# A change to a kernel

A Trainium2 kernel in raw Bass. Each change is traced through the code before it is run; then its result is given, and at the end why.

## The inputs

From the reference program:

~~~python
kernel_name = 'mk_decoder_preln_d1_seqx_r8_6e700e'
~~~

The reference program's inputs, by name, type and shape:

~~~text
x: float32 [2, 512, 128]
ctx_768: float32 [2, 77, 96]
L0_attn_W_qkv: float32 [384, 128]
L0_attn_W_o: float32 [128, 128]
L0_xattn_Wq: float32 [128, 128]
L0_xattn_bq: float32 [128]
L0_xattn_Wk: float32 [96, 128]
L0_xattn_bk: float32 [128]
L0_xattn_Wv: float32 [96, 128]
L0_xattn_bv: float32 [128]
L0_xattn_W1: float32 [128, 256]
L0_xattn_b1: float32 [256]
L0_xattn_W2: float32 [256, 128]
L0_xattn_b2: float32 [128]
L0_ffn_gate_w: float32 [128, 8]
L0_ffn_w1: float32 [8, 128, 512]
L0_ffn_w2: float32 [8, 512, 128]
~~~

## The kernel

This version passes the check below. Parts that the changes do not touch are left out, as marked.

~~~python
from contextlib import ExitStack
import numpy as np
import concourse.bass as bass
from concourse import mybir
F32 = mybir.dt.float32
BF16 = mybir.dt.bfloat16
F32R = mybir.dt.float32r
ALU = mybir.AluOpType
ACT = mybir.ActivationFunctionType
AX = mybir.AxisListType
P = 128
B, S, C, H = 2, 512, 128, 16
HD = C // H
NT = S // P
M, CT = 77, 96
MP = 80
E, CAP, FF = 8, 2 * S // 8, 512
NC = FF // P
G = 4
NG = H // G
SCALE = float(np.float32(HD ** -0.5))
EPS = 1e-5
PARTS = 3
SLOT_ROWS = PARTS * PARTS * HD
ALIBI = SLOT_ROWS
MAXROW = P - 2
VW = 32
def max_units(kind):
    if kind == "cross":
        return [(t, tuple(range(G)), M) for t in range(NT)]
    return ([(3, (h,), 4 * P) for h in range(G)] + [(2, (h,), 3 * P) for h in range(G)]
            + [(1, (0, 1), 2 * P), (1, (2, 3), 2 * P), (0, (0, 1, 2, 3), P)])
def exp_units(kind):
    if kind == "cross":
        return [(S * h, S, [(h, 0, 0, 0)]) for h in range(G)]
    units = []
    for a in (0, 2):
        for h in (a, a + 1):
            units.append((2 * S * h, S, [(h, 0, 0, 0)]))
            units.append((2 * S * h + S, S, [(h, 1, 0, 1), (h, 3, 3 * P, 3)]))
        units.append((2 * S * G + S * (a // 2), S, [(a, 2, 0, 2), (a + 1, 2, 2 * P, 2)]))
    return units
def together(*streams):
    clocks, places, merged = [0.0] * len(streams), [0] * len(streams), []
    while any(p < len(st) for p, st in zip(places, streams)):
        _, i = min((c, i) for i, c in enumerate(clocks) if places[i] < len(streams[i]))
        weight, entry = streams[i][places[i]]
        merged.append((weight, entry))
        clocks[i] += weight
        places[i] += 1
    return merged
def schedule():
    def maxima(n):
        return [(0.6, ("max", n, i)) for i in range(len(max_units(KIND(n))))] + [(1.0, ("negmax", n)), (0, ("negrow", n))]
    def finish(n):
        return [(0.9, ("values", n, j)) for j in range(NT if KIND(n) == "self" else 1)] \
            + [(0.6, ("values_out", n)), (1.2, ("output", n))]
    def step(n, ahead=()):
        entries = []
        add = entries.append
        exp = [("scores", n, i) for i in range(len(exp_units(KIND(n))))]
        mx = [("max", m, i) for m in ahead for i in range(len(max_units(KIND(m))))]
        n_slots = max(len(exp), len(mx))
        chunks = [entry for _, entry in finish(n - 1)] if n not in FIRST else []
        for i in range(n_slots):
            if i < len(exp):
                add((W_SLOT, exp[i]))
            for _ in range(-(-len(mx) // (n_slots - i))):
                add((0 if i < len(exp) else W_SLOT, mx.pop(0)))
                m, last = entries[-1][1][1:]
                if last == len(max_units(KIND(m))) - 1:
                    add((0, ("negmax", m)))
                    pending.append((m, i))
            if pending and (pending[0][1] + 2 == i or pending[0][1] > i >= 1):
                add((0, ("negrow", pending.pop(0)[0])))
            if chunks and i >= (3 if n_slots > 6 else 1):
                add((0, chunks.pop(0)))
        entries.extend((W_SLOT / 2, c) for c in chunks)
        return entries
    pending = []
    W_SLOT = 0.85
    def tail(b):
        return [(1.6, ("onT", b)), (2.4, ("residual", b)), (2.0, ("norm", b)), (1.8, ("xnT", 1, b)), (4, ("q2", b))]
    def mlp(b):
        return [(1.6, ("onT", B + b)), (1.8, ("hidden", b, 0)), (1.8, ("hidden", b, 1)), (3.4, ("mlp", b)),
                (2.0, ("norm", B + b)), (1.8, ("xnT", 2, b)), (2.2, ("gate", b)), (1.2, ("probs", b)),
                (1.5, ("choice", b))]
    def selection(b):
        return [(1.4, ("top", b, r)) for r in range(ROUNDS)] + [(1.6, ("slots", b)), (1, ("slotsT", b))]
    def experts(b):
        first, last = b * E, (b + 1) * E
        entries = [("choose", first), ("gather", first), ("turn", first), ("choose", first + 1)]
        for k in range(first, last):
            entries.append(("experts_hidden", k))
            if k + 1 < last:
                entries.append(("gather", k + 1))
            if k > first:
                entries.append(("combine", k - 1))
            entries.append(("experts_out", k))
            if k + 1 < last:
                entries.append(("turn", k + 1))
            if k + 2 < last:
                entries.append(("choose", k + 2))
        entries += [("combine", last - 1), ("finish", b)]
        return [(W_EXPERT / 6, entry) for entry in entries]
    W_EXPERT = 4.0
    order = maxima(0) + maxima(1)
    order += step(0, [2]) + step(1, [3]) + step(2, [4]) + step(3, [5]) + step(4, [6])
    order += together(step(5, [7]) + step(6) + step(7, [8, 9]), tail(0))
    order += step(8, [10])
    order += together(step(9, [11]) + step(10) + step(11) + finish(11), tail(1))
    order += together(maxima(12) + maxima(13) + step(12, [14]) + step(13, [15]) + step(14) + step(15) + finish(15)
                      + mlp(1), mlp(0) + selection(0))
    order += together(experts(0), selection(1))
    order += experts(1)
    return [entry for _, entry in order]
GROUPS = [("self", b, g) for b in range(B) for g in range(NG)] + [("cross", b, g) for b in range(B) for g in range(NG)]
NGR = len(GROUPS)
ROUNDS = CAP // 8
FIRST = (0, 12)
def KIND(n):
    return GROUPS[n][0]
MX_FIRST, ST_FIRST = [0], [0]
for _kind, _, _ in GROUPS:
    MX_FIRST.append(MX_FIRST[-1] + len(max_units(_kind)))
    ST_FIRST.append(ST_FIRST[-1] + len(exp_units(_kind)))
def play(handlers):
    for what, *args in schedule():
        if what in handlers:
            handlers[what](*args)
def decoder_block(nc, x, first, ctxw, late, rows, k_fixed, q_fixed, k2_fixed, mw1, mw2, out):
    MXB, STB = 3, 3
    ctx = ExitStack()
    with ctx:
        def sb(name, shape, dt=F32):
            return ctx.enter_context(nc.sbuf_tensor(name, shape, dt))
        def sem(name):
            return ctx.enter_context(nc.semaphore(name))
        def cut(tile, *widths):
            at, res = 0, []
            for w in widths:
                res.append(tile[:, at:at + w])
                at += w
            return res
        ps = [ctx.enter_context(nc.psum_tensor(f"bank{i}", [P, 512], F32)) for i in range(8)]
        mx_banks = [ps[2], ps[3], ps[6]]
# ... lines 147 to 158 left out
        wqkvT_sb, ident_sb = cut(first_sb, 3 * C, C)
        ctxw_sb = sb("ctxw_sb", [CT, 2 * C + B * MP])
        wk_sb, wv_sb, ctxT_sb = cut(ctxw_sb, C, C, B * MP)
        late_sb = sb("late_sb", [P, 7 * C + 4 + E])
        woT_sb, wq_sb, w1_sb, w2_sb, iota_sb, b1_sb, bq_sb, bk_sb, gw_sb = cut(late_sb, C, C, 2 * C, 2 * C, C, 2, 1, 1, E)
        rows_sb = sb("rows_sb", [P, 2 * C])
        bv_sb, b2_sb = rows_sb[0:M, 0:C], rows_sb[:, C:2 * C]
        identb = sb("identb", [P, P], BF16)
        maskb = sb("maskb", [P, P], BF16)
        full = [sb(f"full{i}", [P, S]) for i in range(2)]
        rest = [sb(f"rest{i}", [P, S]) for i in range(2)]
        qparts = [sb(f"qparts{i}", [P, PARTS, S], BF16) for i in range(2)]
        kparts = [sb(f"kparts{i}", [P, PARTS, S], BF16) for i in range(2)]
        Qs = [sb(f"Qs{b}", [P, H, S], BF16) for b in range(B)]
        Ks = [sb(f"Ks{b}", [P, H, S], BF16) for b in range(B)]
        K2s = sb("K2s", [P, H, B * MP], BF16)
        Vs = [sb(f"Vs{b}", [P, NT, H, VW]) for b in range(B)]
        V2s = sb("V2s", [M, B, H, VW])
        prob = [sb(f"prob{i}", [P, 5 * 2 * S]) for i in range(2)]
        nmax = [sb(f"nmax{i}", [P, NT, G]) for i in range(2)]
        nmp = [sb(f"nmp{i}", [P, NT, 2, G], BF16) for i in range(2)]
        nmT = [sb(f"nmT{i}", [2 * G, S], BF16) for i in range(2)]
        oT = [sb(f"oT{i}", [P, S]) for i in range(2)]
        rden = sb("rden", [P, NT, G])
        on = [sb(f"on{b}", [P, NT, C]) for b in range(B)]
        onT = sb("onT", [P, S])
        mw1_sb = Ks[0][:].rearrange("p h s -> p (h s)").bitcast(F32).rearrange("p (e f) -> p e f", e=E)
        mw2_sb = Ks[1][:].rearrange("p h s -> p (h s)").bitcast(F32).rearrange("p (e c n) -> p e c n", e=E, c=NC)
        q32 = [Qs[b][:].rearrange("p h s -> p (h s)").bitcast(F32) for b in range(B)]
        h1 = [q32[b][:, 0:2 * S].rearrange("p (j s) -> p j s", j=2) for b in range(B)]
        work, sel, slot = ([q32[b][0:E, i * S:(i + 1) * S] for b in range(B)] for i in (2, 3, 4))
# ... lines 190 to 203 left out
        q_scr = [nc.dram_tensor(f"q_scr{i}", (PARTS, HD * H, S), BF16, kind="Internal").ap() for i in range(2 * B)]
        k_scr = [nc.dram_tensor(f"k_scr{b}", (PARTS, HD * H, S), BF16, kind="Internal").ap() for b in range(B)]
        k2_scr = nc.dram_tensor("k2_scr", (PARTS, HD * H, B * MP), BF16, kind="Internal").ap()
# ... lines 207 to 209 left out
        s_late = sem("s_late")
        s_moew = sem("s_moew")
        s_const = sem("s_const")
        s_fixed = [sem(f"s_fixed{b}") for b in range(B)]
        s_fixed2 = sem("s_fixed2")
        s_vpad = sem("s_vpad")
        s_dve = sem("s_dve")
# ... lines 217 to 220 left out
        s_xn = sem("s_xn")
        s_xnTp = sem("s_xnTp")
        s_xnT = sem("s_xnT")
        s_qp = sem("s_qp")
        s_kp = sem("s_kp")
        s_vp = sem("s_vp")
        s_qfull = sem("s_qfull")
        s_kfull = sem("s_kfull")
        s_qparts = sem("s_qparts")
        s_kparts = sem("s_kparts")
        s_qscr = sem("s_qscr")
        s_kscr = sem("s_kscr")
        s_qstack = [sem(f"s_qstack{i}") for i in range(2 * B)]
        s_kstack = [sem(f"s_kstack{i}") for i in range(B + 1)]
        s_v = sem("s_v")
        s_v2 = sem("s_v2")
        s_mx = sem("s_mx")
        s_mxfree = sem("s_mxfree")
        s_nmp = sem("s_nmp")
        s_nmTp = sem("s_nmTp")
        s_nmT = sem("s_nmT")
        s_nmrow = [sem(f"s_nmrow{i}") for i in range(2)]
        s_st = sem("s_st")
        s_exp = sem("s_exp")
# ... lines 245 to 279 left out
        s_out = sem("s_out")
        q_banks, k_banks, v_banks = (ps[4], ps[7]), (ps[5], ps[0], ps[5]), (ps[6], ps[1], ps[6])
        block = ctx.enter_context(nc.Block())
        @block.sync
        def _(sp):
            def stack_q(i, b):
                sp.wait_ge(s_qparts, i + 1)
                sp.dma_start(q_scr[i].rearrange("p c s -> c p s"), qparts[i % 2][:]).then_inc(s_qscr, 16)
                sp.wait_ge(s_qscr, 16 * (i + 1))
                rows = PARTS * HD
                if i >= B:
                    sp.wait_ge(s_st, ST_FIRST[NG * (b + 1)])
                for p in range(PARTS):
                    src = q_scr[i][p].rearrange("(d h) s -> d (h s)", d=HD).unsqueeze(0).to_broadcast([PARTS, HD, H * S])
                    sp.dma_start(Qs[b][rows * p:rows * p + rows].rearrange("p h s -> p (h s)"), src)\
                        .then_inc(s_qstack[i], 16)
            def stack_k(i, tile, scr, buf, width):
                sp.wait_ge(s_kparts, i + 1)
                sp.dma_start(scr.rearrange("p c s -> c p s"), buf[:, :, 0:width]).then_inc(s_kscr, 16)
                sp.wait_ge(s_kscr, 16 * (i + 1))
                rows = PARTS * HD
                src = scr.rearrange("p (d h) s -> (p d) (h s)", d=HD)
                for r in range(PARTS):
                    sp.dma_start(tile[rows * r:rows * r + rows].rearrange("p h s -> p (h s)"), src)\
                        .then_inc(s_kstack[i], 16)
            xv = x.rearrange("b (t p) c -> p b t c", p=P)
            sp.dma_start(x_sb[:, 0], xv[:, 0]).then_inc(s_x[0], 16)
            sp.dma_start(first_sb[:], first).then_inc(s_first, 16)
            sp.dma_start(x_sb[:, 1], xv[:, 1]).then_inc(s_x[1], 16)
            sp.dma_start(ctxw_sb[:], ctxw).then_inc(s_ctxw, 16)
            sp.dma_start(Ks[0][SLOT_ROWS:P], k_fixed).then_inc(s_fixed[0], 16)
            sp.dma_start(Qs[0][SLOT_ROWS:P], q_fixed).then_inc(s_fixed[0], 16)
            sp.dma_start(late_sb[:], late).then_inc(s_late, 16)
            sp.dma_start(rows_sb[:], rows.partition_broadcast(P)).then_inc(s_late, 16)
            stack_q(0, 0)
            stack_k(0, Ks[0], k_scr[0], kparts[0], S)
            sp.dma_start(Ks[1][SLOT_ROWS:P], k_fixed).then_inc(s_fixed[1], 16)
            sp.dma_start(Qs[1][SLOT_ROWS:P], q_fixed).then_inc(s_fixed[1], 16)
            stack_q(1, 1)
            stack_k(1, Ks[1], k_scr[1], kparts[1], S)
            sp.dma_start(K2s[SLOT_ROWS:P], k2_fixed).then_inc(s_fixed2, 16)
            stack_k(2, K2s, k2_scr, kparts[0], B * MP)
            def negmax(n):
                kind, b, g = GROUPS[n]
                sp.wait_ge(s_nmT, n + 1)
                sp.dma_start(Qs[b][MAXROW:P, G * g:G * g + G], nmT[n % 2][:]).then_inc(s_nmrow[n % 2], 16)
                if n == B * NG:
                    sp.wait_ge(s_st, ST_FIRST[B * NG])
                    sp.dma_start(mw1_sb, mw1).then_inc(s_moew, 16)
                    sp.dma_start(mw2_sb, mw2).then_inc(s_moew, 16)
            def finish(b):
                sp.wait_ge(s_fin, b + 1)
                sp.dma_start(out.rearrange("b (t p) c -> p b t c", p=P)[:, b], x_sb[:, b]).then_inc(s_out, 16)
            play({"negrow": negmax, "q2": lambda b: stack_q(B + b, b), "finish": finish})
            sp.wait_ge(s_out, 16 * B)
        @block.gpsimd
        def _(pool):
            links = 0
            def link(ins):
                nonlocal links
                links += 1
                ins.then_inc(s_pool, 1)
                pool.wait_ge(s_pool, links)
            def rstd_of(n, b):
                pool.wait_ge(s_var, n + 1)
                pool.tensor_tensor(rstd[:, NT * b:NT * b + NT], veps[:, NT * b:NT * b + NT], neghalf[:],
                                   ALU.pow).then_inc(s_rstd, 1)
            def split_keys(i, width):
                pool.wait_ge(s_kfull, i + 1)
                if i >= 2:
                    pool.wait_ge(s_kscr, 16 * (i - 1))
                p, f, r = kparts[i % 2], full[1][:, 0:width], rest[1][:, 0:width]
                link(pool.tensor_copy(p[:, 0, 0:width], f))
                link(pool.tensor_tensor(r, f, p[:, 0, 0:width], ALU.subtract))
                link(pool.tensor_copy(p[:, 1, 0:width], r))
                pool.tensor_tensor(p[:, 2, 0:width], r, p[:, 1, 0:width], ALU.subtract).then_inc(s_kparts, 1)
                pool.wait_ge(s_kparts, i + 1)
            link(pool.memset(neghalf[:], -0.5))
            pool.memset(V2s[:], 0.0).then_inc(s_vpad, 1)
            pool.memset(Vs[0][:], 0.0).then_inc(s_vpad, 1)
            rstd_of(0, 0)
            link(pool.memset(maskb[:], 0.0))
            pool.affine_select(out=maskb[:], in_=maskb[:], compare_op=ALU.is_ge, fill=-1e30, base=0,
                               pattern=[[-1, P]], channel_multiplier=1).then_inc(s_const, 1)
            pool.wait_ge(s_vpad, 2)
            pool.memset(V2s[:, :, :, HD:HD + 1], 1.0).then_inc(s_vpad, 1)
            pool.memset(Vs[0][:, :, :, HD:HD + 1], 1.0).then_inc(s_vpad, 1)
            rstd_of(1, 1)
            split_keys(0, S)
            pool.memset(Vs[1][:], 0.0).then_inc(s_vpad, 1)
            pool.wait_ge(s_vpad, 5)
            pool.memset(Vs[1][:, :, :, HD:HD + 1], 1.0).then_inc(s_vpad, 1)
            split_keys(1, S)
            split_keys(2, B * MP)
            link(pool.memset(ones[:], 1.0))
            def scores(n, i):
                if KIND(n) == "cross":
                    return
                at, width, blocks = exp_units("self")[i]
                pool.wait_ge(s_exp, ST_FIRST[n] + i + 1)
                nb = len(blocks)
                if nb == 1:
                    v = prob[n % 2][:, at:at + P].unsqueeze(1)
                else:
                    step = blocks[1][2]
                    v = prob[n % 2][:, at:at + S].rearrange("p (n s) -> p n s", s=P)[:, 0:step // P + 1:step // P, :]
                pool.affine_select(out=v, in_=v, compare_op=ALU.is_ge, fill=0.0, base=0,
                                   pattern=[[0, nb], [1, P]], channel_multiplier=-1).then_inc(s_causal, 1)
            play({"scores": scores,
                  "norm": lambda i: rstd_of(B + i, i % B)})
        @block.scalar
        def _(act):
            def copy_xnT(i, b, bank):
                act.wait_ge(s_xnTp, i + 1)
                act.copy(xnT[:, b], bank[:]).then_inc(s_xnT, 1)
            def copy_values(b):
                act.wait_ge(s_vp, b + 1)
                act.wait_ge(s_vpad, 4 + 2 * b)
                act.copy(Vs[b][:, :, :, 0:HD], v_banks[b][:].rearrange("p (t h d) -> p t h d", t=NT, d=HD))\
                    .then_inc(s_v, 1)
            def copy_keys(i, width):
                act.wait_ge(s_kp, i + 1)
                if i >= 1:
                    act.wait_ge(s_kparts, i)
                if i < B:
                    act.copy(full[1][:, 0:width], k_banks[i][:, 0:width]).then_inc(s_kfull, 1)
                else:
                    act.activation(full[1][:, 0:width], k_banks[i][:, 0:width], ACT.Identity, bias=bk_sb[:, 0:1])\
                        .then_inc(s_kfull, 1)
            for b in range(B):
                copy_xnT(b, b, ps[2 + b])
                copy_keys(b, S)
                copy_values(b)
            act.wait_ge(s_vp, 3)
            for b in range(B):
                act.copy(V2s[:, b, :, 0:HD], v_banks[2][0:M, b * C:(b + 1) * C].rearrange("p (h d) -> p h d", d=HD))\
                    .then_inc(s_v, 1)
            act.wait_ge(s_late, 32)
            copy_keys(2, B * MP)
            def negmax_out(n):
                act.wait_ge(s_nmTp, n + 1)
                if n >= 2:
                    act.wait_ge(s_nmrow[n % 2], 16 * (n // 2))
                act.copy(nmT[n % 2][:], tp_bank[:].bitcast(BF16)[0:2 * G, 0:S]).then_inc(s_nmT, 1)
            def scores(n, i):
                rows = P if KIND(n) == "self" else M
                at, width, blocks = exp_units(KIND(n))[i]
                seq = ST_FIRST[n] + i
                act.wait_ge(s_st, seq + 1)
                if n >= 2:
                    act.wait_ge(s_pv, n - 1)
                act.activation(prob[n % 2][0:rows, at:at + width], st_banks[seq % STB][0:rows, 0:width],
                               ACT.Exp).then_inc(s_exp, 1)
            def values_out(n):
                act.wait_ge(s_pv, n + 1)
                if n >= 2:
                    act.wait_ge(s_oTp, n - 1)
                act.copy(oT[n % 2][:], pv_bank[:]).then_inc(s_oT, 1)
            def hidden_mlp(b, j):
                act.wait_ge(s_h1p, 2 * b + j + 1)
                act.activation(h1[b][:, j], tp_bank[:], ACT.Relu, bias=b1_sb[:, j:j + 1]).then_inc(s_h1, 1)
            def gate(b):
                act.wait_ge(s_gz, b + 1)
                act.activation(pr[b][:], pr[b][:], ACT.Exp).then_inc(s_gexp, 1)
            def turn(k):
                act.wait_ge(s_turn, k + 1)
                if k >= 2:
                    act.wait_ge(s_comb, k - 1)
                act.copy(scatter[k % 2][:], turn_bank[:].rearrange("p (t s) -> p t s", t=NT)).then_inc(s_scatter, 1)
            def experts_hidden(k):
                act.wait_ge(s_hid, k + 1)
                if k >= 2:
                    act.wait_ge(s_yp, k - 1)
                act.activation(hidden[k % 2], hid_banks[k % 2][:], ACT.Gelu).then_inc(s_gelu, 1)
            def experts_out(k):
                act.wait_ge(s_yp, k + 1)
                act.wait_ge(s_pslot, k + 1)
                if k >= 2:
                    act.wait_ge(s_comb, k - 1)
                act.activation(ys[k % 2][:, 0], y_bank[:, 0:C], ACT.Copy, scale=pslot[k % 2][:, 0:1])\
                    .then_inc(s_yhi, 1)
            play({"negrow": negmax_out, "scores": scores, "values_out": values_out,
                  "xnT": lambda ln, b: copy_xnT(B * ln + b, b, tp_bank), "hidden": hidden_mlp, "gate": gate,
                  "turn": turn, "experts_hidden": experts_hidden, "experts_out": experts_out})
        @block.vector
        def _(dve):
            links = 0
            def link(ins):
                nonlocal links
                links += 1
                ins.then_inc(s_dve, 1)
                dve.wait_ge(s_dve, links)
            def statistics(b):
                for t in range(NT):
                    ins = dve.bn_stats(stats[:, t], x_sb[:, b, t])
                link(ins)
                for t in range(NT):
                    ins = dve.bn_aggr(mv[:, NT * b + t], stats[:, t])
                link(ins)
                dve.tensor_scalar(veps[:, NT * b:NT * b + NT], mv[:, NT * b:NT * b + NT, 1], EPS, None, ALU.add)\
                    .then_inc(s_var, 1)
            def normalise_tokens(n, b):
                dve.wait_ge(s_rstd, n + 1)
                for t in range(NT):
                    i = NT * b + t
                    ins = dve.tensor_scalar(xn[:, b, t], x_sb[:, b, t], mv[:, i, 0:1], rstd[:, i:i + 1],
                                            ALU.subtract, ALU.mult)
                ins.then_inc(s_xn, 1)
                dve.wait_ge(s_xn, n + 1)
            def split_queries(i, bank, bias):
                dve.wait_ge(s_qp, i + 1)
                p, f, r = qparts[i % 2], full[0][:], rest[0][:]
                if i >= 2:
                    dve.wait_ge(s_qscr, 16 * (i - 1))
                dve.tensor_scalar(f, bank[:], bias, SCALE, ALU.add, ALU.mult).then_inc(s_qfull, 1)
                dve.wait_ge(s_qfull, i + 1)
                link(dve.tensor_copy(p[:, 0], f))
                link(dve.tensor_tensor(r, f, p[:, 0], ALU.subtract))
                link(dve.tensor_copy(p[:, 1], r))
                dve.tensor_tensor(p[:, 2], r, p[:, 1], ALU.subtract).then_inc(s_qparts, 1)
            dve.wait_ge(s_x[0], 16)
            statistics(0)
            normalise_tokens(0, 0)
            dve.wait_ge(s_first, 16)
            dve.tensor_copy(identb[:], ident_sb).then_inc(s_identb, 1)
            dve.wait_ge(s_x[1], 16)
            statistics(1)
            normalise_tokens(1, 1)
            for b in range(B):
                split_queries(b, q_banks[b], 0.0)
            dve.wait_ge(s_v, 2 * B)
            dve.wait_ge(s_late, 32)
            for b in range(B):
                v = V2s[:, b, :, 0:HD]
                dve.tensor_tensor(v, v, bv_sb.rearrange("p (h d) -> p h d", d=HD), ALU.add).then_inc(s_v2, 1)
            def maxima(n, i):
                t, heads, keys = max_units(KIND(n))[i]
                seq = MX_FIRST[n] + i
                dve.wait_ge(s_mx, seq + 1)
                bank = mx_banks[seq % MXB][:, 0:len(heads) * keys].rearrange("p (h k) -> p h k", k=keys)
                dve.tensor_reduce(nmax[n % 2][:, t, heads[0]:heads[0] + len(heads)], bank, AX.X, ALU.max,
                                  negate=True).then_inc(s_mxfree, 1)
            def negmax(n):
                dve.wait_ge(s_mxfree, MX_FIRST[n + 1])
                if n >= 2:
                    dve.wait_ge(s_nmTp, n - 1)
                link(dve.tensor_copy(nmp[n % 2][:, :, 0, :], nmax[n % 2][:]))
                dve.tensor_tensor(nmp[n % 2][:, :, 1, :], nmax[n % 2][:], nmp[n % 2][:, :, 0, :], ALU.subtract)\
                    .then_inc(s_nmp, 1)
            def output(n):
                kind, b, g = GROUPS[n]
                dve.wait_ge(s_oTp, n + 1)
                tp = tp_bank[:].rearrange("p (t h w) -> p t h w", t=NT, w=VW)
                link(dve.reciprocal(rden[:], tp[:, :, :, HD]))
                w = G * HD
                o = on[b][:, :, w * g:w * g + w].rearrange("p t (h d) -> p t h d", d=HD)
                dve.tensor_tensor(o, tp[:, :, :, 0:HD], rden[:].unsqueeze(3).to_broadcast([P, NT, G, HD]),
                                  ALU.mult).then_inc(s_on, 1)
                dve.wait_ge(s_on, n + 1)
            def copy_onT(i):
                dve.wait_ge(s_onTp, i + 1)
                dve.tensor_copy(onT[:], tp_bank[:]).then_inc(s_onT, 1)
            def add_residual(i, b):
                dve.wait_ge(s_resp, i + 1)
                xb = x_sb[:, b].rearrange("p t c -> p (t c)")
                dve.tensor_tensor(xb, tp_bank[:], xb, ALU.add).then_inc(s_res, 1)
                dve.wait_ge(s_res, i + 1)
                if i >= B:
                    link(dve.tensor_tensor(x_sb[:, b], x_sb[:, b], b2_sb.unsqueeze(1).to_broadcast([P, NT, C]),
                                           ALU.add))
                statistics(b)
            def split_tokens(ln, b):
                if ln < 2:
                    return
                link(dve.tensor_copy(xns[b][:, 0], xn[:, b]))
                dve.tensor_tensor(xns[b][:, 1], xn[:, b], xns[b][:, 0], ALU.subtract).then_inc(s_xns, 1)
            def gate(b):
                dve.wait_ge(s_gate, b + 1)
                z = tp_bank[:, 0:NT * E].rearrange("p (n e) -> p n e", e=E)
                link(dve.tensor_reduce(gmax[:], z, AX.X, ALU.max))
                dve.tensor_tensor(pr[b][:], z, gmax[:].unsqueeze(2).to_broadcast([P, NT, E]), ALU.subtract)\
                    .then_inc(s_gz, 1)
            def probs(b):
                dve.wait_ge(s_gexp, b + 1)
                link(dve.tensor_reduce(gsum[:], pr[b][:], AX.X, ALU.add))
                link(dve.reciprocal(gsum[:], gsum[:]))
                dve.tensor_tensor(pr[b][:], pr[b][:], gsum[:].unsqueeze(2).to_broadcast([P, NT, E]), ALU.mult)\
                    .then_inc(s_pr, 1)
                dve.wait_ge(s_pr, b + 1)
            def choice(b):
                link(dve.tensor_copy(prs[b][:, :, :, 0], pr[b][:]))
                dve.tensor_tensor(prs[b][:, :, :, 1], pr[b][:], prs[b][:, :, :, 0], ALU.subtract).then_inc(s_prs, 1)
                dve.wait_ge(s_prT, b + 1)
                dve.tensor_copy(work[b], tp_bank[0:E, :]).then_inc(s_work, 1)
                dve.wait_ge(s_work, b + 1)
            def top(b, r):
                link(dve.max(top8[:], work[b]))
                link(dve.match_replace(work[b], top8[:], work[b], -1.0))
            def slots(b):
                link(dve.tensor_scalar(sel[b], work[b], 0.0, None, ALU.is_lt))
                link(dve.tensor_tensor_scan(slot[b], sel[b], ones[:], 0.0, ALU.add, ALU.mult))
                dve.tensor_tensor(slot[b], slot[b], sel[b], ALU.mult).then_inc(s_slot, 1)
            def slotsT(b):
                dve.wait_ge(s_slotT, b + 1)
                dve.tensor_copy(slT[b][:], tp_bank[:, 0:NT * E].rearrange("p (t n) -> p t n", t=NT)).then_inc(s_slT, 1)
                dve.wait_ge(s_slT, b + 1)
            def choose(k):
                b, e = divmod(k, E)
                if k >= 2:
                    dve.wait_ge(s_turn, k - 1)
                dve.tensor_tensor(onehot[k % 2][:], iota_sb.unsqueeze(1).to_broadcast([P, NT, CAP]),
                                  slT[b][:, :, e:e + 1].to_broadcast([P, NT, CAP]), ALU.is_equal)\
                    .then_inc(s_onehot, 1)
            def gather(k):
                dve.wait_ge(s_gather, k + 1)
                if k >= 2:
                    dve.wait_ge(s_hid, k - 1)
                bank = gather_banks[k % 2]
                dve.tensor_copy(xin[k % 2], bank[:, 0:CAP]).then_inc(s_xin, 1)
                if k >= 2:
                    dve.wait_ge(s_y, k - 1)
                dve.tensor_reduce(pslot[k % 2][:], bank[:, CAP:CAP + 2], AX.X, ALU.add).then_inc(s_pslot, 1)
            def experts_out(k):
                dve.wait_ge(s_yhi, k + 1)
                dve.wait_ge(s_pslot, k + 1)
                dve.scalar_tensor_tensor(ys[k % 2][:, 1], y_bank[:, 0:C], pslot[k % 2][:, 0:1], ys[k % 2][:, 0],
                                         ALU.mult, ALU.subtract).then_inc(s_y, 1)
            def finish(b):
                dve.wait_ge(s_comb, E * (b + 1))
                xb = x_sb[:, b].rearrange("p t c -> p (t c)")
                dve.tensor_tensor(xb, comb_bank[:], xb, ALU.add).then_inc(s_fin, 1)
# ... lines 611 to 617 left out
        def _(pe):
            def transposed(bank, tiles):
                for t in range(NT):
                    src = tiles(t)
                    ins = pe.transpose(bank[0:src.shape[1], t * P:t * P + P], src, ident_sb)
                return ins
            pe.wait_ge(s_first, 16)
            for b in range(B):
                pe.wait_ge(s_xn, b + 1)
                transposed(ps[2 + b], lambda t: xn[:, b, t]).then_inc(s_xnTp, 1)
                pe.wait_ge(s_xnT, b + 1)
                pe.matmul(k_banks[b][:], wqkvT_sb[:, C:2 * C], xnT[:, b], start=True, stop=True).then_inc(s_kp, 1)
                pe.matmul(q_banks[b][:], wqkvT_sb[:, 0:C], xnT[:, b], start=True, stop=True).then_inc(s_qp, 1)
                for t in range(NT):
# ... lines 632 to 636 left out
            for b in range(B):
                ins = pe.matmul(v_banks[2][0:M, b * C:(b + 1) * C], ctxT_sb[:, MP * b:MP * b + M], wv_sb, start=True,
                                stop=True)
            ins.then_inc(s_vp, 1)
            pe.wait_ge(s_kfull, 1)
            pe.matmul(k_banks[2][:, 0:B * MP], wk_sb, ctxT_sb, start=True, stop=True).then_inc(s_kp, 1)
            pe.wait_ge(s_const, 1)
            pe.wait_ge(s_identb, 1)
            pe.wait_ge(s_xnT, B)
            pe.wait_ge(s_v, 2 * B)
            pe.wait_ge(s_kfull, 3)
            pe.wait_ge(s_qfull, B)
            def operands(n):
                kind, b, g = GROUPS[n]
                if kind == "self":
                    return Qs[b][:, G * g:G * g + G], Ks[b][:, G * g:G * g + G]
                return Qs[b][:, G * g:G * g + G], K2s[:, G * g:G * g + G, MP * b:MP * b + M]
            def max_scores(n, i):
                kind, b, g = GROUPS[n]
                q, k = operands(n)
                t, heads, keys = max_units(kind)[i]
                seq = MX_FIRST[n] + i
                if i == 0:
                    if kind == "self":
                        pe.wait_ge(s_qstack[b], 16 * PARTS)
                        pe.wait_ge(s_kstack[b], 16 * PARTS)
                        pe.wait_ge(s_fixed[b], 32)
                    else:
                        pe.wait_ge(s_qstack[B + b], 16 * PARTS)
                        pe.wait_ge(s_kstack[B], 16 * PARTS)
                        pe.wait_ge(s_fixed2, 16)
                if seq >= MXB:
                    pe.wait_ge(s_mxfree, seq - MXB + 1)
                bank = mx_banks[seq % MXB]
                for j, h in enumerate(heads):
                    ins = pe.matmul(bank[:, j * keys:(j + 1) * keys], q[0:MAXROW, h, t * P:(t + 1) * P],
                                    k[0:MAXROW, h, 0:keys], start=(j == 0), stop=(kind == "cross"),
                                    skip_group_check=True)
                    if kind == "self":
                        ins = pe.matmul(bank[:, (j + 1) * keys - P:(j + 1) * keys], identb[:], maskb[:],
                                        start=False, stop=True, skip_group_check=True)
                ins.then_inc(s_mx, 1)
            def negmax(n):
                pe.wait_ge(s_nmp, n + 1)
                take_tp((s_nmT, n + 1))
                for t in range(NT):
                    ins = pe.transpose(tp_bank[:].bitcast(BF16)[0:2 * G, t * P:(t + 1) * P],
                                       nmp[n % 2][:, t].rearrange("p i h -> p (i h)"), identb[:])
                ins.then_inc(s_nmTp, 1)
            def scores(n, i):
                kind, b, g = GROUPS[n]
                q, k = operands(n)
                at, width, blocks = exp_units(kind)[i]
                seq = ST_FIRST[n] + i
                if i == 0:
                    pe.wait_ge(s_nmrow[n % 2], 16 * (n // 2 + 1))
                if seq >= STB:
                    pe.wait_ge(s_exp, seq - STB + 1)
                for m, (h, j, col, qt) in enumerate(blocks):
                    rows, keys = (P, k[:, h, j * P:(j + 1) * P]) if kind == "self" else (M, k[:, h, :])
                    ins = pe.matmul(st_banks[seq % STB][0:rows, col:col + S - qt * P], keys, q[:, h, qt * P:S],
                                    start=(m == 0), stop=True, skip_group_check=True)
                ins.then_inc(s_st, 1)
# ... lines 700 to 719 left out
            def take_tp(user):
                nonlocal tp_user
                if tp_user:
                    pe.wait_ge(*tp_user)
                tp_user = user
            def output(n):
                pe.wait_ge(s_oT, n + 1)
                take_tp((s_on, n + 1))
                transposed(tp_bank, lambda t: oT[n % 2][:, t * P:(t + 1) * P]).then_inc(s_oTp, 1)
            def turn_on(i):
                pe.wait_ge(s_on, NG * (i + 1))
                take_tp((s_onT, i + 1))
                transposed(tp_bank, lambda t: on[i % B][:, t]).then_inc(s_onTp, 1)
            def residual(b):
                pe.wait_ge(s_late, 32)
                pe.wait_ge(s_onT, b + 1)
                take_tp((s_res, b + 1))
                for t in range(NT):
                    ins = pe.matmul(tp_bank[:, t * C:(t + 1) * C], onT[:, t * P:(t + 1) * P], woT_sb, start=True,
                                    stop=True)
                ins.then_inc(s_resp, 1)
            def turn_xn(ln, b):
                i = B * ln + b
                pe.wait_ge(s_xn, i + 1)
                take_tp((s_xnT, i + 1))
                transposed(tp_bank, lambda t: xn[:, b, t]).then_inc(s_xnTp, 1)
            def q2(b):
                pe.wait_ge(s_xnT, B + b + 1)
                take_tp((s_qfull, B + b + 1))
                pe.matmul(tp_bank[:], wq_sb, xnT[:, b], start=True, stop=True).then_inc(s_qp, 1)
            def hidden_mlp(b, j):
                pe.wait_ge(s_onT, B + b + 1)
                take_tp((s_h1, 2 * b + j + 1))
                pe.matmul(tp_bank[:], w1_sb[:, j * C:(j + 1) * C], onT[:], start=True, stop=True).then_inc(s_h1p, 1)
            def mlp(b):
                pe.wait_ge(s_h1, 2 * b + 2)
                take_tp((s_res, B + b + 1))
                for t in range(NT):
                    for j in range(2):
                        ins = pe.matmul(tp_bank[:, t * C:(t + 1) * C], h1[b][:, j, t * P:(t + 1) * P],
                                        w2_sb[:, j * C:(j + 1) * C], start=(j == 0), stop=(j == 1),
                                        skip_group_check=True)
                ins.then_inc(s_resp, 1)
            def gate(b):
                pe.wait_ge(s_xnT, 2 * B + b + 1)
                take_tp((s_gz, b + 1))
                for t in range(NT):
                    ins = pe.matmul(tp_bank[:, t * E:(t + 1) * E], xnT[:, b, t * P:(t + 1) * P], gw_sb, start=True,
                                    stop=True)
                ins.then_inc(s_gate, 1)
            def choice(b):
                pe.wait_ge(s_pr, b + 1)
                take_tp((s_work, b + 1))
                transposed(tp_bank, lambda t: pr[b][:, t]).then_inc(s_prT, 1)
            def slots(b):
                pe.wait_ge(s_slot, b + 1)
                take_tp((s_slT, b + 1))
                for t in range(NT):
                    ins = pe.transpose(tp_bank[:, t * E:(t + 1) * E], slot[b][:, t * P:(t + 1) * P],
                                       ident_sb[0:E, 0:E])
                ins.then_inc(s_slotT, 1)
# ... lines 781 to 794 left out
                                    stop=(t == NT - 1), skip_group_check=True)
                ins.then_inc(s_gather, 1)
            def turn(k):
                if k >= 1:
                    pe.wait_ge(s_scatter, k)
                transposed(turn_bank, lambda t: onehot[k % 2][:, t].bitcast(F32)).then_inc(s_turn, 1)
            def experts_hidden(k):
                b, e = divmod(k, E)
                if k == 0:
                    pe.wait_ge(s_moew, 32)
                pe.wait_ge(s_xin, k + 1)
                if k >= 2:
                    pe.wait_ge(s_gelu, k - 1)
                for c in range(NC):
                    ins = pe.matmul(hid_banks[k % 2][:, c * CAP:(c + 1) * CAP], mw1_sb[:, e, c * P:(c + 1) * P],
                                    xin[k % 2], start=(c == 0), stop=True, skip_group_check=True)
                ins.then_inc(s_hid, 1)
            def experts_out(k):
                b, e = divmod(k, E)
                pe.wait_ge(s_gelu, k + 1)
                if k >= 1:
                    pe.wait_ge(s_y, k)
                for c in range(NC):
                    ins = pe.matmul(y_bank[:, 0:C], hidden[k % 2][:, c * CAP:(c + 1) * CAP], mw2_sb[:, e, c],
                                    start=(c == 0), stop=(c == NC - 1))
                ins.then_inc(s_yp, 1)
            def combine(k):
# ... lines 822 to 831 left out
                ins.then_inc(s_comb, 1)
            play({"max": max_scores, "negrow": negmax, "scores": scores, "values": values, "output": output,
                  "onT": turn_on, "residual": residual, "xnT": turn_xn, "q2": q2, "hidden": hidden_mlp, "mlp": mlp,
                  "gate": gate, "choice": choice, "slotsT": slots, "gather": gather, "turn": turn, "experts_hidden": experts_hidden,
                  "experts_out": experts_out, "combine": combine})
def bf16_parts(v):
    out = []
    for _ in range(PARTS):
        hi = (v.view(np.uint32) & np.uint32(0xFFFF0000)).view(np.float32)
        out.append((hi.view(np.uint32) >> 16).astype(np.uint16))
        v = (v - hi).astype(np.float32)
    return np.stack(out)
def fixed_rows(rows, width):
    out = np.zeros((P - SLOT_ROWS, H, width), np.uint16)
    for row, bits in rows:
        out[row - SLOT_ROWS] = bits
    return out
def shape_constants():
    slopes = np.float32([(2.0 ** -0.5) ** (i + 1) for i in range(H)])
    alibi = bf16_parts(np.ascontiguousarray(-(slopes[:, None] * np.arange(S, dtype=np.float32)[None, :])))
    one = np.uint16(0x3F80)
    return {
        "k_fixed": fixed_rows([(ALIBI + i, alibi[i]) for i in range(PARTS)] + [(MAXROW, one), (MAXROW + 1, one)], S),
        "q_fixed": fixed_rows([(ALIBI + i, one) for i in range(PARTS)], S),
        "k2_fixed": fixed_rows([(MAXROW, one), (MAXROW + 1, one)], B * MP),
    }
def kernel(x, ctx_768, L0_attn_W_qkv, L0_attn_W_o, L0_xattn_Wq, L0_xattn_bq, L0_xattn_Wk, L0_xattn_bk,
# ... lines 859 to 861 left out
    from concourse.bass_utils import run_bass_kernel_spmd
    a = np.asarray
    def channel_first(w):
        return w.reshape(w.shape[0], H, HD).transpose(0, 2, 1).reshape(w.shape[0], C)
    wqkvT = a(L0_attn_W_qkv).T
    padded = np.zeros((CT, B, MP), np.float32)
    padded[:, :, 0:M] = a(ctx_768).transpose(2, 0, 1)
    iota = np.broadcast_to(np.arange(1, P + 1, dtype=np.float32), (P, P))
    data = {
        "x": a(x),
        "first": np.concatenate([channel_first(wqkvT[:, 0:C]), channel_first(wqkvT[:, C:2 * C]),
                                 wqkvT[:, 2 * C:], np.eye(P, dtype=np.float32)], axis=1),
        "ctxw": np.concatenate([channel_first(a(L0_xattn_Wk)), a(L0_xattn_Wv), padded.reshape(CT, B * MP)], axis=1),
        "late": np.concatenate([
# ... lines 876 to 886 left out
    for name, v in data.items():
        v = np.ascontiguousarray(v)
        arrays[f"in_{name}"] = v
        t = nc.dram_tensor(f"in_{name}", v.shape, mybir.dt.from_np(v.dtype), kind="ExternalInput").ap()
        args[name] = t.bitcast(BF16) if v.dtype == np.uint16 else t
    out = nc.dram_tensor("out", (B, S, C), F32, kind="ExternalOutput").ap()
# ... lines 893 to 896 left out
~~~

## The check

Each version is built for the chip and then run in the instruction-level simulator with its race detector on. The run must end, and the outputs must be finite and agree with the reference within bounds. A version can fail by a data race, a semaphore race, a deadlock, NaN or inf, wrong values, a read of memory that it has not written, or a refusal by the build. The simulator fills memory that was never written with NaN and refuses most reads of bytes that still belong to an earlier tile.

## Change 1, to the kernel above

~~~diff
--- before.py
+++ after.py
@@ -23,7 +23,8 @@
 PARTS = 3
 SLOT_ROWS = PARTS * PARTS * HD
 ALIBI = SLOT_ROWS
-MAXROW = P - 2
+MAXROW = 96
+ROWS = MAXROW + 2
 VW = 32
 def max_units(kind):
     if kind == "cross":
@@ -104,13 +105,13 @@
         entries += [("combine", last - 1), ("finish", b)]
         return [(W_EXPERT / 6, entry) for entry in entries]
     W_EXPERT = 4.0
-    order = maxima(0) + maxima(1)
+    order = maxima(0) + maxima(1) + [(0, ("context_keys",))]
     order += step(0, [2]) + step(1, [3]) + step(2, [4]) + step(3, [5]) + step(4, [6])
     order += together(step(5, [7]) + step(6) + step(7, [8, 9]), tail(0))
     order += step(8, [10])
     order += together(step(9, [11]) + step(10) + step(11) + finish(11), tail(1))
     order += together(maxima(12) + maxima(13) + step(12, [14]) + step(13, [15]) + step(14) + step(15) + finish(15)
-                      + mlp(1), mlp(0) + selection(0))
+                      + mlp(1), mlp(0) + selection(0), [(5, ("weights", i)) for i in range(4)])
     order += together(experts(0), selection(1))
     order += experts(1)
     return [entry for _, entry in order]
@@ -128,6 +129,11 @@
     for what, *args in schedule():
         if what in handlers:
             handlers[what](*args)
+def split(engine, link, parts, value, rest):
+    link(engine.tensor_copy(parts[:, 0], value))
+    link(engine.tensor_tensor(rest, value, parts[:, 0], ALU.subtract))
+    link(engine.tensor_copy(parts[:, 1], rest))
+    return engine.tensor_tensor(parts[:, 2], rest, parts[:, 1], ALU.subtract)
 def decoder_block(nc, x, first, ctxw, late, rows, k_fixed, q_fixed, k2_fixed, mw1, mw2, out):
     MXB, STB = 3, 3
     ctx = ExitStack()
@@ -165,8 +171,8 @@
         bv_sb, b2_sb = rows_sb[0:M, 0:C], rows_sb[:, C:2 * C]
         identb = sb("identb", [P, P], BF16)
         maskb = sb("maskb", [P, P], BF16)
-        full = [sb(f"full{i}", [P, S]) for i in range(2)]
-        rest = [sb(f"rest{i}", [P, S]) for i in range(2)]
+        full = [sb(f"full{i}", [P, S]) for i in range(3)]
+        rest = [sb(f"rest{i}", [P, S]) for i in range(3)]
         qparts = [sb(f"qparts{i}", [P, PARTS, S], BF16) for i in range(2)]
         kparts = [sb(f"kparts{i}", [P, PARTS, S], BF16) for i in range(2)]
         Qs = [sb(f"Qs{b}", [P, H, S], BF16) for b in range(B)]
@@ -227,7 +233,7 @@
         s_qfull = sem("s_qfull")
         s_kfull = sem("s_kfull")
         s_qparts = sem("s_qparts")
-        s_kparts = sem("s_kparts")
+        s_kparts = [sem(f"s_kparts{i}") for i in range(B + 1)]
         s_qscr = sem("s_qscr")
         s_kscr = sem("s_kscr")
         s_qstack = [sem(f"s_qstack{i}") for i in range(2 * B)]
@@ -294,7 +300,7 @@
                     sp.dma_start(Qs[b][rows * p:rows * p + rows].rearrange("p h s -> p (h s)"), src)\
                         .then_inc(s_qstack[i], 16)
             def stack_k(i, tile, scr, buf, width):
-                sp.wait_ge(s_kparts, i + 1)
+                sp.wait_ge(s_kparts[i], 1)
                 sp.dma_start(scr.rearrange("p c s -> c p s"), buf[:, :, 0:width]).then_inc(s_kscr, 16)
                 sp.wait_ge(s_kscr, 16 * (i + 1))
                 rows = PARTS * HD
@@ -307,30 +313,34 @@
             sp.dma_start(first_sb[:], first).then_inc(s_first, 16)
             sp.dma_start(x_sb[:, 1], xv[:, 1]).then_inc(s_x[1], 16)
             sp.dma_start(ctxw_sb[:], ctxw).then_inc(s_ctxw, 16)
-            sp.dma_start(Ks[0][SLOT_ROWS:P], k_fixed).then_inc(s_fixed[0], 16)
-            sp.dma_start(Qs[0][SLOT_ROWS:P], q_fixed).then_inc(s_fixed[0], 16)
+            sp.dma_start(Ks[0][SLOT_ROWS:ROWS], k_fixed).then_inc(s_fixed[0], 16)
+            sp.dma_start(Qs[0][SLOT_ROWS:ROWS], q_fixed).then_inc(s_fixed[0], 16)
             sp.dma_start(late_sb[:], late).then_inc(s_late, 16)
             sp.dma_start(rows_sb[:], rows.partition_broadcast(P)).then_inc(s_late, 16)
+            stack_k(0, Ks[0], k_scr[0], kparts[0], S)
             stack_q(0, 0)
-            stack_k(0, Ks[0], k_scr[0], kparts[0], S)
-            sp.dma_start(Ks[1][SLOT_ROWS:P], k_fixed).then_inc(s_fixed[1], 16)
-            sp.dma_start(Qs[1][SLOT_ROWS:P], q_fixed).then_inc(s_fixed[1], 16)
+            sp.dma_start(Ks[1][SLOT_ROWS:ROWS], k_fixed).then_inc(s_fixed[1], 16)
+            sp.dma_start(Qs[1][SLOT_ROWS:ROWS], q_fixed).then_inc(s_fixed[1], 16)
             stack_q(1, 1)
             stack_k(1, Ks[1], k_scr[1], kparts[1], S)
-            sp.dma_start(K2s[SLOT_ROWS:P], k2_fixed).then_inc(s_fixed2, 16)
-            stack_k(2, K2s, k2_scr, kparts[0], B * MP)
             def negmax(n):
                 kind, b, g = GROUPS[n]
                 sp.wait_ge(s_nmT, n + 1)
-                sp.dma_start(Qs[b][MAXROW:P, G * g:G * g + G], nmT[n % 2][:]).then_inc(s_nmrow[n % 2], 16)
-                if n == B * NG:
+                sp.dma_start(Qs[b][MAXROW:ROWS, G * g:G * g + G], nmT[n % 2][:]).then_inc(s_nmrow[n % 2], 16)
+            def context_keys():
+                sp.dma_start(K2s[SLOT_ROWS:ROWS], k2_fixed).then_inc(s_fixed2, 16)
+                stack_k(2, K2s, k2_scr, kparts[0], B * MP)
+            def weights(i):
+                if i == 0:
                     sp.wait_ge(s_st, ST_FIRST[B * NG])
-                    sp.dma_start(mw1_sb, mw1).then_inc(s_moew, 16)
-                    sp.dma_start(mw2_sb, mw2).then_inc(s_moew, 16)
+                tile, src = ((mw1_sb, mw1), (mw2_sb, mw2))[i // 2]
+                half = slice(i % 2 * (E // 2), (i % 2 + 1) * (E // 2))
+                sp.dma_start(tile[:, half], src[:, half]).then_inc(s_moew, 16)
             def finish(b):
                 sp.wait_ge(s_fin, b + 1)
                 sp.dma_start(out.rearrange("b (t p) c -> p b t c", p=P)[:, b], x_sb[:, b]).then_inc(s_out, 16)
-            play({"negrow": negmax, "q2": lambda b: stack_q(B + b, b), "finish": finish})
+            play({"negrow": negmax, "q2": lambda b: stack_q(B + b, b), "finish": finish,
+                  "context_keys": context_keys, "weights": weights})
             sp.wait_ge(s_out, 16 * B)
         @block.gpsimd
         def _(pool):
@@ -344,16 +354,6 @@
                 pool.wait_ge(s_var, n + 1)
                 pool.tensor_tensor(rstd[:, NT * b:NT * b + NT], veps[:, NT * b:NT * b + NT], neghalf[:],
                                    ALU.pow).then_inc(s_rstd, 1)
-            def split_keys(i, width):
-                pool.wait_ge(s_kfull, i + 1)
-                if i >= 2:
-                    pool.wait_ge(s_kscr, 16 * (i - 1))
-                p, f, r = kparts[i % 2], full[1][:, 0:width], rest[1][:, 0:width]
-                link(pool.tensor_copy(p[:, 0, 0:width], f))
-                link(pool.tensor_tensor(r, f, p[:, 0, 0:width], ALU.subtract))
-                link(pool.tensor_copy(p[:, 1, 0:width], r))
-                pool.tensor_tensor(p[:, 2, 0:width], r, p[:, 1, 0:width], ALU.subtract).then_inc(s_kparts, 1)
-                pool.wait_ge(s_kparts, i + 1)
             link(pool.memset(neghalf[:], -0.5))
             pool.memset(V2s[:], 0.0).then_inc(s_vpad, 1)
             pool.memset(Vs[0][:], 0.0).then_inc(s_vpad, 1)
@@ -365,12 +365,16 @@
             pool.memset(V2s[:, :, :, HD:HD + 1], 1.0).then_inc(s_vpad, 1)
             pool.memset(Vs[0][:, :, :, HD:HD + 1], 1.0).then_inc(s_vpad, 1)
             rstd_of(1, 1)
-            split_keys(0, S)
             pool.memset(Vs[1][:], 0.0).then_inc(s_vpad, 1)
             pool.wait_ge(s_vpad, 5)
             pool.memset(Vs[1][:, :, :, HD:HD + 1], 1.0).then_inc(s_vpad, 1)
-            split_keys(1, S)
-            split_keys(2, B * MP)
+            for i, width in ((1, S), (2, B * MP)):
+                pool.wait_ge(s_kfull, i + 1)
+                if i == 2:
+                    pool.wait_ge(s_kscr, 16)
+                split(pool, link, kparts[i % 2][:, :, 0:width], full[2][:, 0:width], rest[2][:, 0:width])\
+                    .then_inc(s_kparts[i], 1)
+                pool.wait_ge(s_kparts[i], 1)
             link(pool.memset(ones[:], 1.0))
             def scores(n, i):
                 if KIND(n) == "cross":
@@ -399,12 +403,12 @@
                     .then_inc(s_v, 1)
             def copy_keys(i, width):
                 act.wait_ge(s_kp, i + 1)
-                if i >= 1:
-                    act.wait_ge(s_kparts, i)
+                if i == 2:
+                    act.wait_ge(s_kparts[1], 1)
                 if i < B:
-                    act.copy(full[1][:, 0:width], k_banks[i][:, 0:width]).then_inc(s_kfull, 1)
+                    act.copy(full[1 + i][:, 0:width], k_banks[i][:, 0:width]).then_inc(s_kfull, 1)
                 else:
-                    act.activation(full[1][:, 0:width], k_banks[i][:, 0:width], ACT.Identity, bias=bk_sb[:, 0:1])\
+                    act.activation(full[2][:, 0:width], k_banks[i][:, 0:width], ACT.Identity, bias=bk_sb[:, 0:1])\
                         .then_inc(s_kfull, 1)
             for b in range(B):
                 copy_xnT(b, b, ps[2 + b])
@@ -488,15 +492,12 @@
                 dve.wait_ge(s_xn, n + 1)
             def split_queries(i, bank, bias):
                 dve.wait_ge(s_qp, i + 1)
-                p, f, r = qparts[i % 2], full[0][:], rest[0][:]
+                f = full[0][:]
                 if i >= 2:
                     dve.wait_ge(s_qscr, 16 * (i - 1))
                 dve.tensor_scalar(f, bank[:], bias, SCALE, ALU.add, ALU.mult).then_inc(s_qfull, 1)
                 dve.wait_ge(s_qfull, i + 1)
-                link(dve.tensor_copy(p[:, 0], f))
-                link(dve.tensor_tensor(r, f, p[:, 0], ALU.subtract))
-                link(dve.tensor_copy(p[:, 1], r))
-                dve.tensor_tensor(p[:, 2], r, p[:, 1], ALU.subtract).then_inc(s_qparts, 1)
+                split(dve, link, qparts[i % 2], f, rest[0][:]).then_inc(s_qparts, 1)
             dve.wait_ge(s_x[0], 16)
             statistics(0)
             normalise_tokens(0, 0)
@@ -505,6 +506,8 @@
             dve.wait_ge(s_x[1], 16)
             statistics(1)
             normalise_tokens(1, 1)
+            dve.wait_ge(s_kfull, 1)
+            split(dve, link, kparts[0], full[1][:], rest[1][:]).then_inc(s_kparts[0], 1)
             for b in range(B):
                 split_queries(b, q_banks[b], 0.0)
             dve.wait_ge(s_v, 2 * B)
@@ -649,8 +652,8 @@
             def operands(n):
                 kind, b, g = GROUPS[n]
                 if kind == "self":
-                    return Qs[b][:, G * g:G * g + G], Ks[b][:, G * g:G * g + G]
-                return Qs[b][:, G * g:G * g + G], K2s[:, G * g:G * g + G, MP * b:MP * b + M]
+                    return Qs[b][0:ROWS, G * g:G * g + G], Ks[b][0:ROWS, G * g:G * g + G]
+                return Qs[b][0:ROWS, G * g:G * g + G], K2s[0:ROWS, G * g:G * g + G, MP * b:MP * b + M]
             def max_scores(n, i):
                 kind, b, g = GROUPS[n]
                 q, k = operands(n)
@@ -801,7 +804,7 @@
             def experts_hidden(k):
                 b, e = divmod(k, E)
                 if k == 0:
-                    pe.wait_ge(s_moew, 32)
+                    pe.wait_ge(s_moew, 64)
                 pe.wait_ge(s_xin, k + 1)
                 if k >= 2:
                     pe.wait_ge(s_gelu, k - 1)
@@ -842,7 +845,7 @@
         v = (v - hi).astype(np.float32)
     return np.stack(out)
 def fixed_rows(rows, width):
-    out = np.zeros((P - SLOT_ROWS, H, width), np.uint16)
+    out = np.zeros((ROWS - SLOT_ROWS, H, width), np.uint16)
     for row, bits in rows:
         out[row - SLOT_ROWS] = bits
     return out
~~~

### Trace

1. Hunks in order.
- Constants: `MAXROW` goes from 126 to 96, and `ROWS = 98` is new.
- `schedule`: a `context_keys` entry after `maxima(1)`, and a third stream of four `weights` entries.
- New module function `split`.
- `full` and `rest` go from 2 to 3 buffers; `s_kparts` becomes a list of 3.
- SP: `stack_k` waits `s_kparts[i]`; fixed-row DMAs end at `ROWS`; `stack_k(0)` precedes `stack_q(0)`; the K2s work moves to `context_keys`; expert weights go in four DMAs.
- Pool: `split_keys` goes; keys 1 and 2 use `full[2]`, `rest[2]`.
- ACT: `copy_keys` targets `full[1]`, `full[2]`, `full[2]`, with one wait removed.
- DVE: splits key 0 and uses `split` for queries.
- PE: operands cut to 98 rows; `s_moew` awaited at 64.
- Host: `fixed_rows` has 26 rows.

2. Row layout. HD = 8, so SLOT_ROWS = 72 and the stacked parts fill rows 0..71 (3 DMAs of 24). `fixed_rows` is `np.zeros((ROWS - SLOT_ROWS, ...))`, 26 rows. ALiBi indexes 0..2; the ones for the maximum index 96-72 = 24 and 25, the last legal index. Tensor slices `[SLOT_ROWS:ROWS]` are also 26 partitions, and DRAM shapes follow `v.shape`. Rows 75..95 are written as zeros in both Q and K.

3. Does any matmul read rows 98..127, now unwritten? `operands` returns `Qs[b][0:ROWS...]`, `Ks[b][0:ROWS...]`, `K2s[0:ROWS...]`. `max_scores` takes `q[0:MAXROW]`, 96 rows: 72 stacked, 3 ALiBi, 21 zero rows. `scores` takes all 98, both operands starting at partition 0. The max row is excluded from the first and included in the second, as the arithmetic needs. In cross groups Q's ALiBi ones meet K2s zeros. The later views on these bytes, `h1`, `mw1_sb` and `mw2_sb`, are written over all 128 partitions before their readers; `work`, `sel`, `slot` are partitions 0..7, written by DVE first. No printed reader touches 98..127 beforehand.

4. The max row DMA: `Qs[b][MAXROW:ROWS, G*g:G*g+G]` is 2 x 4 x 512 from `nmT` 8 x 512, the same element order as with 126..127. It must land after `q_fixed` zeroed rows 96..97. SP waits `s_nmT`, fed by PE transposes after `max_scores`, which waited `s_fixed[b]` at 32. Ordered.

5. Key 0. PE makes `k_banks[0]` (bank 5); ACT `copy_keys(0)` writes `full[1]`, `s_kfull` = 1. DVE: `dve.wait_ge(s_kfull, 1)`, then `split(dve, link, kparts[0], full[1][:], rest[1][:])`. Three ops are linked through `s_dve`, so each same-engine read-after-write has a semaphore, which the Trainium skill's VectorE page says DRAIN alone does not supply. The last increments `s_kparts[0]`. Can DVE block here on itself? ACT needs `s_xnTp` 1 and `s_kp` 1; PE needs `s_xn` 1, already given. No cycle.

6. Key 1. ACT no longer waits for key 0's split before `full[1 + i]`. With i = 1 that is `full[2]`, which has no earlier reader, so the removed wait guarded only the former sharing. Pool waits `s_kfull` 2, splits into `kparts[1]` with `rest[2]`, and increments `s_kparts[1]`.

7. Key 2. ACT overwrites `full[2][:, 0:160]` after `act.wait_ge(s_kparts[1], 1)`; Pool's reads of `full[2]` were linked before that final op. Pool overwrites `kparts[0]` after `pool.wait_ge(s_kscr, 16)`. Could that 16 come from mixed DMAs? SP waits `16 * (i + 1)` before issuing the next scratch write, so 16 means DMA 0 finished. That DMA followed `s_kparts[0]`, so DVE's writes are ordered too. Pool has also waited `s_kparts[1]` before reusing `rest[2]`. Bank 5's reuse by PE is held by `pe.wait_ge(s_kfull, 1)`.

8. `split` operands. `kparts[0]` and `qparts[i % 2]` are tensors and `[:, 0]` gives [128, 512]; Pool passes a `[:, :, 0:width]` view. All are SBUF, legal for Pool and DVE. `rest` is a parameter inside the function, and callers pass `rest[0][:]` from the outer list. No shadowing.

9. SP preamble. `stack_k(0)` waits `s_kparts[0]`, which DVE issues before `split_queries(0)`. Then `stack_q(0)`, `stack_q(1)`, `stack_k(1)` need `s_qparts` 1, 2 and `s_kparts[1]`; Pool's `s_kparts[1]` needs only `s_kfull` 2. All arise without SP beyond the input loads already issued.

10. `context_keys` sits after negrow 0 and 1. Does something before it need K2s? PE needs `s_kstack[B]` and `s_fixed2` first at max of group 8, in `step(7, [8, 9])`. SP reaches `context_keys` after negrow 1, whose chain needs self groups 0 and 1 only. ACT's `copy_keys(2)` and Pool's split 2 depend on `s_kparts[1]`, `s_late`, `s_kscr` 16, none on `context_keys`. `s_kscr` reaches 48. The tuple `("context_keys",)` unpacks to no arguments, matching the handler.

11. Weights. `together` with a third stream leaves the relative order of the first two unchanged, since each clock advances only on its own entry. Entries arrive at clocks 0, 5, 10, 15. `weights(0)` waits `s_st >= ST_FIRST[8]`: every self score finished, thus both Ks are dead for readers; all those steps precede this point on PE. `weights(1..3)` follow on SP behind the wait. Slices are 0:4 and 4:8 of E for each tile, covering 8 experts. Four DMAs give 64, equal to `pe.wait_ge(s_moew, 64)`; on the full total, shared increments are harmless. All four precede `experts(0)`.

12. Did the wait formerly inside negmax(8) guard later row DMAs? Row DMA 9 overwrites Qs[0] heads 4..7, read by self group 1. Its `s_nmT` follows a PE transpose issued after those scores, and the TensorE page states MATMULs complete in program order. Still ordered.

13. The source shape of `mw1`, `mw2` for `src[:, half]` is set in omitted lines of `kernel`; nothing printed contradicts expert on axis 1. Other aliases are omitted too, likewise the combine, gather and values lines.

14. Space: growth is 2 x 2048 = 4096 bytes per partition. Printed tensors, with `x_sb` (4096) and `first_sb` (2048) inferred from use, come to about 182,256 bytes, against about 212,992 usable by the SBUF page. Some 30 KiB remains for `xn`, `xnT`, `xns`, `onehot`, `scatter` and smaller tiles, whose declarations are omitted. The total cannot be formed; this is a residual risk.

15. Weighing: no printed ordering, count or shape fails. The riskiest new access is Pool's rewrite of `kparts[0]`, previously filled by DVE, closed by `pool.wait_ge(s_kscr, 16)`. Remaining doubt lies in SBUF space and the omitted weight shapes. The forecast is that the version passes.

Verdict before the run: it passes the check (chance of passing: 86 in 100).

### Result

The version passed the check.

## Why change 1 passed

A near version failed with a semaphore race:

~~~text
SemaphoreRace: Pool (I-177) increments semaphore 125:s_kparts from 1 to 2 and is not ordered after SP (I-61)'s wait for it >= 1, which can be met by DVE (I-1011) (incremented it to 1) and also by this update: on hardware the wait may pass after either.
~~~

From that version to this one:

~~~diff
--- before.py
+++ after.py
@@ -234,5 +234,5 @@
         s_kfull = sem("s_kfull")
         s_qparts = sem("s_qparts")
-        s_kparts = sem("s_kparts")
+        s_kparts = [sem(f"s_kparts{i}") for i in range(B + 1)]
         s_qscr = sem("s_qscr")
         s_kscr = sem("s_kscr")
@@ -301,5 +301,5 @@
                         .then_inc(s_qstack[i], 16)
             def stack_k(i, tile, scr, buf, width):
-                sp.wait_ge(s_kparts, i + 1)
+                sp.wait_ge(s_kparts[i], 1)
                 sp.dma_start(scr.rearrange("p c s -> c p s"), buf[:, :, 0:width]).then_inc(s_kscr, 16)
                 sp.wait_ge(s_kscr, 16 * (i + 1))
@@ -374,6 +374,6 @@
                     pool.wait_ge(s_kscr, 16)
                 split(pool, link, kparts[i % 2][:, :, 0:width], full[2][:, 0:width], rest[2][:, 0:width])\
-                    .then_inc(s_kparts, 1)
-                pool.wait_ge(s_kparts, i + 1)
+                    .then_inc(s_kparts[i], 1)
+                pool.wait_ge(s_kparts[i], 1)
             link(pool.memset(ones[:], 1.0))
             def scores(n, i):
@@ -405,5 +405,5 @@
                 act.wait_ge(s_kp, i + 1)
                 if i == 2:
-                    act.wait_ge(s_kparts, i)
+                    act.wait_ge(s_kparts[1], 1)
                 if i < B:
                     act.copy(full[1 + i][:, 0:width], k_banks[i][:, 0:width]).then_inc(s_kfull, 1)
@@ -508,5 +508,5 @@
             normalise_tokens(1, 1)
             dve.wait_ge(s_kfull, 1)
-            split(dve, link, kparts[0], full[1][:], rest[1][:]).then_inc(s_kparts, 1)
+            split(dve, link, kparts[0], full[1][:], rest[1][:]).then_inc(s_kparts[0], 1)
             for b in range(B):
                 split_queries(b, q_banks[b], 0.0)
~~~

The place most likely to break is the keys' completion signal, because key 0's split moves from Pool to DVE while keys 1 and 2 stay on Pool. In the kernel before the change all three increments of `s_kparts` came from Pool, which waited for each one before the next split, so a count of 1 could only mean key 0.

The near version let both engines raise that one counter. Its message names SP's wait for >= 1, which DVE's increment or Pool's can meet. Pool's key 1 split waits for `s_kfull` at 2 and for nothing that DVE's split does. On a chip SP could then copy `kparts[0]` to `k_scr[0]` half written (not run there).

This version has `s_kparts = [sem(f"s_kparts{i}") for i in range(B + 1)]` and `sp.wait_ge(s_kparts[i], 1)`. Each of the three semaphores gets exactly one increment, from one engine. ACT's `act.wait_ge(s_kparts[1], 1)` can likewise only mean Pool's key 1 split.

The deciding rule is that an increment which a wait does not count, but which can also meet it, must be ordered after that wait or after the increments that it counts. The message shows a case with neither order.

The trace in hindsight. The forecast was right. Steps 5 to 7 carry it: they pair DVE with `s_kparts[0]` and Pool with `s_kparts[1]`, and they order the reuse of `full[2]`, `rest[2]` and `kparts[0]`. They never ask what one shared counter would do. Step 15 ranks Pool's rewrite of `kparts[0]` as riskiest; that wait is sound, but the near run shows the signal itself was the weak point. The space sum recounts to 182,256 bytes and the growth to 4096. Step 14 inferred `x_sb` and `first_sb` and lacked other declarations, and step 13 rested on left-out lines of `kernel`. The pass settles both doubts for the build and the simulator.

To carry over. When one of several producers that raise a counting semaphore moves to another engine, check for each threshold whether the other engine's increment can reach it first. One semaphore per producer step removes that question.
